# Sync-queue scheduling of the position-bias writes and reads around the switch from the attention loop to the expert loop

A Trainium2 kernel in raw Bass, reviewed for correctness before it was run.

## The reference

~~~python
import numpy as np
import jax
import jax.numpy as jnp
def _softmax(x, axis=-1):
    return jax.nn.softmax(x, axis=axis)
def _gelu(x):
    return jax.nn.gelu(x, approximate=True)
def _silu(x):
    return jax.nn.silu(x)
def _sigmoid(x):
    return jax.nn.sigmoid(x)
def _layernorm(x, axis=-1, eps=1e-05):
    m = jnp.mean(x, axis=axis, keepdims=True)
    v = jnp.var(x, axis=axis, keepdims=True)
    return (x - m) / jnp.sqrt(v + eps)
def _scatter_add(tgt, idx, src, axis=0):
    return tgt.at[idx].add(src)
def _segment_sum(src, seg, n):
    return jax.ops.segment_sum(src, seg, n)
kernel_name = 'mk_prb_d1_jaxref_r8_ee417d'
def setup_inputs(seed: int=0):
    np.random.seed(seed)
    _w = jnp.asarray
    def _L0_attn_setup():
        import jax, jax.numpy as jnp
        import numpy as np
        import math
        B, T, E, H, DQ, NB, MAXLEN = (4, 128, 128, 16, 64, 10, 128)
        NEG = -1000000000.0
        def _attn_forward(X, Wq, bq, Wk, Wv, Wproj, bproj, Wr, br, b_nd):
            b, t, e = X.shape
            maxlen = b_nd.shape[1]
            nb = b_nd.shape[0]
            h = H
            dq = Wq.shape[1] // h
            Q = (X @ Wq + bq).reshape(b, t, h, dq).transpose(0, 2, 1, 3)
            K = (X @ Wk).reshape(b, t, h, dq).transpose(0, 2, 1, 3)
            V = (X @ Wv).reshape(b, t, h, dq).transpose(0, 2, 1, 3)
            R = (X @ Wr + br).reshape(b, t, h, nb).transpose(0, 2, 1, 3)
            d = jnp.arange(t)[:, None] - jnp.arange(t)[None, :]
            valid = (d >= 0) & (d < maxlen)
            bias = jnp.where(valid, 0.0, NEG).astype(jnp.float32)
            D_ntT = jnp.where(valid[None, :, :], b_nd[:, jnp.clip(d, 0, maxlen - 1)], 0.0)
            extra = jnp.einsum('bhtn,ntp->bhtp', R, D_ntT)
            logits = jnp.einsum('bhtd,bhpd->bhtp', Q, K) / math.sqrt(dq) + bias + extra
            W = jax.nn.softmax(logits, axis=-1)
            A = jnp.einsum('bhtp,bhpd->bhtd', W, V)
            A = A.transpose(0, 2, 1, 3).reshape(b, t, h * dq)
            return A @ Wproj + bproj
        key = jax.random.key(seed)
        k = jax.random.split(key, 10)
        X = jax.random.normal(k[0], (B, T, E), jnp.float32)
        Wq = jax.random.normal(k[1], (E, H * DQ), jnp.float32) * (0.1 / math.sqrt(E))
        bq = jnp.zeros((H * DQ,), jnp.float32)
        Wk = jax.random.normal(k[2], (E, H * DQ), jnp.float32) * (0.2 / math.sqrt(E))
        Wv = jax.random.normal(k[3], (E, H * DQ), jnp.float32) * (1.0 / math.sqrt(E))
        Wproj = jax.random.normal(k[4], (H * DQ, E), jnp.float32) * (1.0 / math.sqrt(H * DQ))
        bproj = jnp.zeros((E,), jnp.float32)
        Wr = jax.random.normal(k[5], (E, H * NB), jnp.float32) * (0.1 / math.sqrt(E))
        br = jnp.zeros((H * NB,), jnp.float32)
        b_nd = jax.random.normal(k[6], (NB, MAXLEN), jnp.float32) * 0.2
        return dict(X=X, Wq=Wq, bq=bq, Wk=Wk, Wv=Wv, Wproj=Wproj, bproj=bproj, Wr=Wr, br=br, b_nd=b_nd)
    _L0_attn_in = _L0_attn_setup()
    def _L0_ffn_setup():
        import jax, jax.numpy as jnp
        import numpy as np
        TOP_K = 2
        key = jax.random.key(seed)
        ks = jax.random.split(key, 6)
        B, T, H, E, F = (2, 256, 128, 8, 512)
        s = 0.02
        return {'hidden_states': jax.random.normal(ks[0], (B, T, H), dtype=jnp.float32), 'router_w': jax.random.normal(ks[1], (E, H), dtype=jnp.float32) * s, 'w1': jax.random.normal(ks[2], (E, F, H), dtype=jnp.float32) * s, 'b1': jax.random.normal(ks[3], (E, F), dtype=jnp.float32) * s, 'w2': jax.random.normal(ks[4], (E, H, F), dtype=jnp.float32) * s, 'b2': jax.random.normal(ks[5], (E, H), dtype=jnp.float32) * s}
    _L0_ffn_in = _L0_ffn_setup()
    _d = {'L0_attn_X': _L0_attn_in['X'], 'L0_attn_Wq': _L0_attn_in['Wq'], 'L0_attn_bq': _L0_attn_in['bq'], 'L0_attn_Wk': _L0_attn_in['Wk'], 'L0_attn_Wv': _L0_attn_in['Wv'], 'L0_attn_Wproj': _L0_attn_in['Wproj'], 'L0_attn_bproj': _L0_attn_in['bproj'], 'L0_attn_Wr': _L0_attn_in['Wr'], 'L0_attn_br': _L0_attn_in['br'], 'L0_attn_b_nd': _L0_attn_in['b_nd'], 'L0_ffn_router_w': _L0_ffn_in['router_w'], 'L0_ffn_w1': _L0_ffn_in['w1'], 'L0_ffn_b1': _L0_ffn_in['b1'], 'L0_ffn_w2': _L0_ffn_in['w2'], 'L0_ffn_b2': _L0_ffn_in['b2']}
    _x0 = _d['L0_attn_X']
    _d['L0_attn_X'] = jax.random.normal(jax.random.fold_in(jax.random.key(seed), 1), (32, 256, 128), dtype=_x0.dtype)
    del _x0
    return _d
def reference(L0_attn_X, L0_attn_Wq, L0_attn_bq, L0_attn_Wk, L0_attn_Wv, L0_attn_Wproj, L0_attn_bproj, L0_attn_Wr, L0_attn_br, L0_attn_b_nd, L0_ffn_router_w, L0_ffn_w1, L0_ffn_b1, L0_ffn_w2, L0_ffn_b2):
    def _L0_attn_ref(X, Wq, bq, Wk, Wv, Wproj, bproj, Wr, br, b_nd):
        import jax, jax.numpy as jnp
        import numpy as np
        import math
        B, T, E, H, DQ, NB, MAXLEN = (4, 128, 128, 16, 64, 10, 128)
        NEG = -1000000000.0
        def _attn_forward(X, Wq, bq, Wk, Wv, Wproj, bproj, Wr, br, b_nd):
            b, t, e = X.shape
            maxlen = b_nd.shape[1]
            nb = b_nd.shape[0]
            h = H
            dq = Wq.shape[1] // h
            Q = (X @ Wq + bq).reshape(b, t, h, dq).transpose(0, 2, 1, 3)
            K = (X @ Wk).reshape(b, t, h, dq).transpose(0, 2, 1, 3)
            V = (X @ Wv).reshape(b, t, h, dq).transpose(0, 2, 1, 3)
            R = (X @ Wr + br).reshape(b, t, h, nb).transpose(0, 2, 1, 3)
            d = jnp.arange(t)[:, None] - jnp.arange(t)[None, :]
            valid = (d >= 0) & (d < maxlen)
            bias = jnp.where(valid, 0.0, NEG).astype(jnp.float32)
            D_ntT = jnp.where(valid[None, :, :], b_nd[:, jnp.clip(d, 0, maxlen - 1)], 0.0)
            extra = jnp.einsum('bhtn,ntp->bhtp', R, D_ntT)
            logits = jnp.einsum('bhtd,bhpd->bhtp', Q, K) / math.sqrt(dq) + bias + extra
            W = jax.nn.softmax(logits, axis=-1)
            A = jnp.einsum('bhtp,bhpd->bhtd', W, V)
            A = A.transpose(0, 2, 1, 3).reshape(b, t, h * dq)
            return A @ Wproj + bproj
        return _attn_forward(X, Wq, bq, Wk, Wv, Wproj, bproj, Wr, br, b_nd)
    def _L0_ffn_ref(hidden_states, router_w, w1, b1, w2, b2):
        import jax, jax.numpy as jnp
        import numpy as np
        TOP_K = 2
        x = hidden_states
        router_logits = jnp.einsum('bth,eh->bte', x, router_w)
        topk_values, topk_indices = jax.lax.top_k(router_logits, TOP_K)
        topk_weights = jax.nn.softmax(topk_values.astype(jnp.float32), axis=-1).astype(x.dtype)
        h1 = jnp.einsum('bth,efh->btef', x, w1) + b1
        h1 = jax.nn.gelu(h1, approximate=False)
        expert_outputs = jnp.einsum('btef,ehf->bteh', h1, w2) + b2
        gather_idx = topk_indices[..., None]
        topk_expert_outputs = jnp.take_along_axis(expert_outputs, gather_idx, axis=2)
        mixed_output = jnp.sum(topk_expert_outputs * topk_weights[..., None], axis=2)
        return mixed_output
    x = L0_attn_X
    xn = _layernorm(x, axis=-1)
    x = x + _L0_attn_ref(xn, L0_attn_Wq, L0_attn_bq, L0_attn_Wk, L0_attn_Wv, L0_attn_Wproj, L0_attn_bproj, L0_attn_Wr, L0_attn_br, L0_attn_b_nd) + _L0_ffn_ref(xn, L0_ffn_router_w, L0_ffn_w1, L0_ffn_b1, L0_ffn_w2, L0_ffn_b2)
    return x
_drawn_inputs = setup_inputs
def setup_inputs(seed=0):
    import zlib
    import numpy as np
    out = dict(_drawn_inputs(seed))
    spreads = {'L0_attn_bq': (0.0, 0.8), 'L0_attn_bproj': (0.0, 0.1), 'L0_attn_br': (0.0, 0.8)}
    factors = {'L0_attn_Wq': 8.0,
     'L0_attn_Wk': 8.0,
     'L0_attn_Wr': 6.967,
     'L0_attn_b_nd': 4.653,
     'L0_ffn_b1': 8.0,
     'L0_ffn_b2': 3.954}
    for name, (base, spread) in spreads.items():
        noise = np.random.default_rng([zlib.crc32(name.encode()), seed]).standard_normal(out[name].shape)
        drawn = base * np.exp(spread * noise) if base else spread * noise
        out[name] = jnp.asarray(drawn.astype(out[name].dtype))
    for name, factor in factors.items():
        out[name] = (out[name] * factor).astype(out[name].dtype)
    return out
~~~

## The kernel before

This version passed the check below.

Parts that the change does not touch are left out, as marked.

~~~python
from contextlib import ExitStack
import concourse.bass as bass
from concourse import mybir
ALU = mybir.AluOpType
ACT = mybir.ActivationFunctionType
AX_X = mybir.AxisListType.X
F32 = mybir.dt.float32
F32R = mybir.dt.float32r
U32 = mybir.dt.uint32
I32 = mybir.dt.int32
P = 128
BANK = 512
NEG = -1.0e9
BIG = 3.0e38
EPS = 1e-5
def at(start, size):
    return slice(start, start + size) if isinstance(start, int) else bass.ds(start, size)
def here(i, h, heads, start):
    return heads if h >= 0 else i > start
def wait_from(engine, semaphore, value):
    if value > 0:
        engine.wait_ge(semaphore, value)
def build(nc, X, Wq, bq, Wk, Wv, Wproj, bproj, Wr, br, b_nd, router_w, w1, b1, w2, b2, out):
    B, T, E = X.shape
    NB, WIN = b_nd.shape
    H = Wr.shape[1] // NB
    DQ = Wq.shape[1] // H
    NX, FF, _ = w1.shape
    TILES = B * T // P
    PAIRS = H // 2
    QUADS = H // 4
    FC = FF // P
    BLOCKS = B * T // BANK
    PER = BANK // P
    TOP = 2
    ROWS = BANK // 2
    RT = ROWS // P
    STEPS = B * T // ROWS
    PLACES = (TOP * B * T - NX) // ROWS + NX
    SURE = TOP * B * T // ROWS
    HALF = B // 2 + 2
    GROUPS = H // PER
    RS = 3 * PER * NB
    RP = 2 * PER * NB
    SCALE = 1.0 / float(DQ) ** 0.5
    PB = 8
    LB = 4
    ROWS_AHEAD = 4
    WEIGHTS = 3
    XR = 2
    assert E == P and WIN == P and T == 2 * P and 2 * DQ == P and FC == 4 and NX == 8 and H == 16 and B == 32
    ctx = ExitStack()
    with ctx:
# ... lines 54 to 61 left out
        def sem(name):
            return ctx.enter_context(nc.semaphore(name))
# ... lines 64 to 218 left out
        ps = ctx.enter_context(nc.psum_tensor("ps", [P, 8, BANK], F32))
        ROW = 2 * P
        skew = nc.dram_tensor("skew", [2 * H * P * ROW], F32)
        x_place = nc.dram_tensor("x_place", [PLACES * ROWS + ROWS, E], F32)
        y_place = nc.dram_tensor("y_place", [PLACES * ROWS, E], F32)
        w1_d = nc.dram_tensor("w1_d", [NX, P, RAW1], F32)
        w2_d = nc.dram_tensor("w2_d", [NX, P, ROW2], F32)
# ... lines 226 to 332 left out
        H_BANK, Y_BANK, XB_BANK = (0, 1, 2, 3), (4, 5), (7, 6)
        S_BANK, PT_BANK, KEY_BANK, HEAD_BANK, MISC_BANK = ((0, 1), (2, 3)), 4, 5, 6, 7
        Q_MEAN_BANK, K_MEAN_BANK, V_MEAN_BANK, WR_MEAN_BANK = (0, 1), (2, 3), (0, 1), 7
        UNITS = [(0, 0, "v", 0, 0, 0), (0, 1, "g", 2, 1, 0), (0, 2, "r", 0, 0, 1), (0, 3, "g", 3, 0, 0),
# ... lines 337 to 339 left out
        START = [(kind, k, t, 0) for _, _, kind, k, t, ahead in UNITS if ahead]
        POSITIONS_OWN = [(g, t) for _, _, kind, g, t, ahead in UNITS if kind == "g" and not ahead]
        POSITIONS_DVE = [(g, t) for _, place, kind, g, t, _ in UNITS if kind == "g" and place == 1]
        POSITIONS_AHEAD = [(g, t) for _, _, kind, g, t, ahead in UNITS if kind == "g" and ahead]
        LAG = 2
        COUNT_AT = 2
        TURN_AT = {4 * i + d: 2 * i + (d == 2) for i in range(NX // 2) for d in (1, 2)}
        ALL, UNIT_AT, TURN_UNIT = list(START), {}, []
        for i in range(B):
            for d, place_at, kind, k, t, ahead in UNITS:
                if ahead and i + 1 == B:
                    continue
                UNIT_AT.setdefault((4 * i + d, place_at), []).append(len(ALL))
                ALL.append((kind, k, t, i + ahead))
                if (d, place_at) == (1, 1) and i == COUNT_AT:
                    UNIT_AT[4 * i + d, 2] = [len(ALL)]
                    ALL.append(("c", 0, 0, i))
                if (d, place_at) in ((1, 1), (2, 1)) and 4 * i + d in TURN_AT:
                    UNIT_AT[4 * i + d, 4 - d] = [len(ALL)]
                    TURN_UNIT.append(len(ALL))
                    ALL.append(("w", TURN_AT[4 * i + d], 0, i))
        DS = 4 * B
        MOVES = (1, 3, 3, 3)
        def moves_from(q):
            at_q = [q + n for n in range(DS - q) for _ in range(MOVES[(q + n) % QUADS])]
            return at_q[:TILES * TOP]
        spread_at, fetch_at = moves_from(4 * 4 + 1), moves_from(4 * HALF + 1)
        assert spread_at[-1] < 4 * HALF - 3 and fetch_at[-1] < DS - 3
        rows_at = [spread_at[4 * j] for j in range(TILES // 2)]
        block_at = [fetch_at[8 * n + 7] for n in range(BLOCKS)]
        def add_at(n, later):
            own = QUADS * (2 * n + 2) + 1 if n + 1 < BLOCKS else 0
            return max(block_at[n] + 1 + later, own)
        def moves_at(table, q):
            return [m for m, at_q in enumerate(table) if at_q == q]
        def unit_taken(engine, n):
            kind, k, t, seq = ALL[n]
            if kind == "v":
                engine.wait_ge(val_made, 4 * seq + (2 * k + t + 1))
            elif kind == "r":
                engine.wait_ge(r_copied, seq + 1)
            elif kind == "g":
                engine.wait_ge(g_made[2 * k + t], seq + 1)
            elif kind == "w":
                engine.wait_ge(w_made, k + 1)
            else:
                engine.wait_ge(counts_taken, 1)
        block = ctx.enter_context(nc.Block())
        @block.sync
        def _(sp):
            x_v = X.rearrange("b (u p) e -> p (b u) e", p=P)
            def load_x(q):
                sp.dma_start(acc[:, 16 * q:16 * q + 16, :], x_v[:, 16 * q:16 * q + 16, :]).then_inc(x_in[q], 16)
            sp.dma_start(rw_r[:, :], router_w).then_inc(small_in, 16)
            sp.dma_start(b_r[:, :], b_nd).then_inc(small_in, 16)
            sp.dma_start(b1_r[:, :], b1.rearrange("e (c f) -> (e c) f", c=FC)).then_inc(small_in, 16)
            load_x(0)
            sp.dma_start(br_row[:, :], br.partition_broadcast(1)).then_inc(wr_in, 16)
            sp.dma_start(wr_r[:, :], Wr).then_inc(wr_in, 16)
            load_x(1)
            sp.dma_start(bq_row[:, :], bq.partition_broadcast(1)).then_inc(wq_in, 16)
            sp.dma_start(wqk_r[:, 0, :], Wq).then_inc(wq_in, 16)
            load_x(2)
            load_x(3)
            sp.dma_start(wqk_r[:, 1, :], Wk).then_inc(wk_in, 16)
            sp.dma_start(wv_r[:, :], Wv).then_inc(wv_in, 16)
            sp.wait_ge(fill_made, 1)
            sp.dma_start(skew_rows(0, 0, H, P, P, ROW),
                         fill[:, :].unsqueeze(1).broadcast_to([P, H, P])).then_inc(filled, 16)
            def write_unit(i, g, t):
                sp.wait_ge(g_made[2 * g + t], i + 1)
                wait_from(sp, skew_in[2 * g + t], i * 16)
                src = gst[:, 2 * (g % 2) + t, :].rearrange("p (h j) -> p h j", h=PER)
                sp.dma_start(skew_rows(t, PER * g, PER, 0, P, ROW), src).then_inc(skew_out[t], 16)
                if t == 1:
                    sp.dma_start(skew_rows(t, PER * g, PER, P, P, ROW), src).then_inc(skew_out[t], 16)
            def read_unit(i, g, t):
                sp.wait_ge(skew_out[t], (i * GROUPS + g + 1) * 16 * (t + 1))
                wait_from(sp, logit_made, i * PAIRS + 2 * (g + 1) - PAIRS)
                dst, src = extra[:, PER * g:PER * g + PER, t * P:(t + 1) * P], skew_rows(t, PER * g, PER, P - 1, P, ROW - 1)
                sp.dma_start(dst, src).then_inc(skew_in[2 * g + t], 16)
            def positions(i, units):
                for n, (g, t) in enumerate(units):
                    write_unit(i, g, t)
                    if n > 0:
                        read_unit(i, *units[n - 1])
                read_unit(i, *units[-1])
            def spread_weights(seq):
                par = seq % 2
                sp.wait_ge(r_low, seq + 1)
                for u in range(2 * GROUPS):
                    wait_from(sp, g_made[u], seq - 1)
                for s, part in enumerate((r_hi, r_hi, r_lo)):
                    for a in range(2):
                        sp.dma_start(rT[par][s * PER * NB:(s + 1) * PER * NB, :, a, :].bitcast(F32),
                                     part[a * PER * NB:(a + 1) * PER * NB, :].bitcast(F32).rearrange("p (k q) -> p k q", q=T)
                                     ).then_inc(r_in[par], 16)
            out_v = out.rearrange("b (u p) e -> p (b u) e", p=P)
            def store(n):
                sp.wait_ge(added, 2 * TOP * (n + 1))
                sp.wait_ge(attn_added, QUADS * (2 * n + 2))
                sp.dma_start(out_v[:, PER * n:PER * n + PER, :], acc[:, PER * n:PER * n + PER, :]).then_inc(out_done, 16)
            zeros = zero[:, :].unsqueeze(1).broadcast_to([P, RT, E])
            zero_v = x_place[:, :].rearrange("(n p r) e -> n p r e", p=P, r=RT)
            def zero_block(n):
                sp.dma_start(zero_v[n, :, :, :], zeros).then_inc(zeroed, 16)
            def zero_pads(experts_of):
                sp.wait_ge(owner_made, 1)
                for e in experts_of:
                    row = sp.value_load(pad_row[0:1, e:e + 1], min_val=0, max_val=PLACES * ROWS)
                    sp.dma_start(x_place[bass.ds(row, ROWS), :].rearrange("(p r) e -> p r e", r=RT), zeros).then_inc(zeroed, 16)
            def fetch_rows(n):
                wait_from(sp, spread[n % XR], n // XR * 128)
                sp.dma_start(xrow[:, n % XR, :, :], x_v[:, PER * n:PER * n + PER, :]).then_inc(xrow_in[n % XR], 16)
            def load_turn(e):
                if e >= 2:
                    sp.wait_ge(misc_psum, TURN_UNIT[e - 2] + 1)
                sp.dma_start(w_raw[:, e % 2, :].rearrange("f (c h) -> f c h", c=FC),
                             w1[e, :, :].rearrange("(c f) h -> f c h", c=FC)).then_inc(w_in[e % 2], 16)
            def store_turn(e):
                sp.wait_ge(w_made, e + 1)
                sp.dma_start(w1_d[e, :, 0:FF], w_turned[:, e % 2, :]).then_inc(w_out[e % 2], 16)
            def others(q):
                if q - 1 in TURN_AT:
                    store_turn(TURN_AT[q - 1])
                    if TURN_AT[q - 1] + 2 < NX:
                        load_turn(TURN_AT[q - 1] + 2)
                if q == 1:
                    load_turn(1)
                if q == 6:
                    sp.dma_start(w1_d[:, :, FF:RAW1].rearrange("e p c -> p e c"),
                                 b1T[:, :].rearrange("p (e c) -> p e c", c=FC)).then_inc(biases_put, 16)
                if q == 7:
                    sp.dma_start(w2_d[:, :, FF:ROW2].rearrange("e p c -> p e c"),
                                 b2.partition_broadcast(P)).then_inc(biases_put, 16)
                if 3 <= q < 3 + PLACES - SURE:
                    zero_block(SURE + q - 3)
                if 13 <= q < 16:
                    zero_pads(range(3 * (q - 13), min(3 * (q - 12), NX)))
                for n in range(BLOCKS):
                    if rows_at[2 * n] - 2 == q:
                        fetch_rows(n)
                    if block_at[n] + 4 == q:
                        store(n)
            def sequence(i, more=True):
                others(4 * i)
                write_unit(i, *POSITIONS_OWN[0])
                write_unit(i, *POSITIONS_OWN[1])
                if more:
                    spread_weights(i + 1)
                read_unit(i, *POSITIONS_OWN[0])
                read_unit(i, *POSITIONS_OWN[1])
                others(4 * i + 1)
                if i == HALF - 1:
                    first_rows(1)
                positions(i, POSITIONS_OWN[2:])
                others(4 * i + 2)
                if i == HALF - 1:
                    first_rows(2)
                if more:
                    positions(i + 1, POSITIONS_AHEAD[:2])
                    others(4 * i + 3)
                    if i == HALF - 1:
                        first_rows(3)
                    positions(i + 1, POSITIONS_AHEAD[2:])
                else:
                    others(4 * i + 3)
            spread_weights(0)
            sp.dma_start(w2_raw[:, :, :], w2.rearrange("e h f -> h e f")).then_inc(w2_in, 16)
            sp.dma_start(wproj[:, :, :], Wproj.rearrange("(k d) e -> d k e", d=P)).then_inc(proj_in, 16)
            sp.dma_start(bproj_bc[:, :], bproj.partition_broadcast(P)).then_inc(bproj_in, 16)
            load_turn(0)
            sp.wait_ge(filled, 16)
            write_unit(0, *POSITIONS_AHEAD[0])
            for e in range(0, NX, 2):
                sp.wait_ge(w2_made, e + 2)
                sp.dma_start(w2_d[e:e + 2, :, 0:FF].rearrange("e p c -> p e c"), w2t[:, e:e + 2, :]).then_inc(w2_put, 16)
            sp.wait_ge(w2_psum, NX)
            read_unit(0, *POSITIONS_AHEAD[0])
            positions(0, POSITIONS_AHEAD[1:])
            sp.wait_ge(small_made, 3)
            sp.wait_ge(zero_made, 1)
            expert = {}
            def first_weights(b):
                g = b % WEIGHTS
                wait_from(sp, w1_low, b - WEIGHTS + 1)
                e = expert[b] = sp.value_load(owner[0:1, b:b + 1], min_val=0, max_val=NX - 1)
                sp.dma_start(w1raw[:, g, :], w1_d[bass.ds(e, 1), :, :].rearrange("a p c -> p (a c)")
                             ).then_inc(w1raw_in[g], 16)
            def second_weights(b):
                g = b % WEIGHTS
                wait_from(sp, y_made, b - WEIGHTS + 1)
                sp.dma_start(w2b[:, g, :], w2_d[bass.ds(expert[b], 1), :, :].rearrange("a p c -> p (a c)")
                             ).then_inc(w2b_in[g], 16)
            xp_v = x_place[:, :].rearrange("(u p) e -> p u e", p=P)
            yp_v = y_place[:, :].rearrange("(u p) e -> p u e", p=P)
            def block_rows(b, v):
                wait_from(sp, xb_psum, b - (ROWS_AHEAD - 1))
                sp.dma_start(placed[:, v, 0:RT, :], xp_v[:, RT * b:RT * b + RT, :]).then_inc(rows_in[v], 16)
            def block_out(b, u):
                sp.wait_ge(y_made, b + 1)
                sp.dma_start(yp_v[:, RT * b:RT * b + RT, :], yrow[:, u, :, :]).then_inc(y_out[u], 16)
            def experts(b, u, v):
                if b + WEIGHTS < PLACES:
                    first_weights(b + WEIGHTS)
                if b + 3 < PLACES:
                    block_rows(b + 3, (v + 3) % ROWS_AHEAD)
                if b + 1 < PLACES:
                    second_weights(b + 1)
                if b > 0:
                    block_out(b - 1, 1 - u)
            def first_rows(d):
                if d == 1:
                    for u in range(2):
                        sp.wait_ge(w_out[u], NX // 2 * 16)
                    sp.wait_ge(biases_put, 32)
                    sp.wait_ge(w2_put, 16 * NX // 2)
                    for n in range(XR):
                        sp.wait_ge(spread[n], TILES * TOP // XR * 16)
                    first_weights(0)
                    block_rows(0, 0)
                elif d == 2:
                    first_weights(1)
                    block_rows(1, 1)
                else:
                    second_weights(0)
                    first_weights(2)
                    block_rows(2, 2)
            for i in range(HALF):
                sequence(i)
            for b in range(PLACES):
                experts(b, b % 2, b % ROWS_AHEAD)
            block_out(PLACES - 1, (PLACES - 1) % 2)
            for i in range(HALF, B):
                sequence(i, i + 1 < B)
            for n in range(BLOCKS):
                if block_at[n] + 4 >= DS:
                    store(n)
            sp.wait_ge(out_done, 16 * BLOCKS)
        XN_DVE = (5, 6, 8, 9, 11, 12, 14, 15)
        def xn_ready(engine, k):
            dve_blocks = sum(1 for b in XN_DVE if b <= k)
            if k in XN_DVE:
                engine.wait_ge(xn_dve, dve_blocks)
            else:
                engine.wait_ge(xn_pool, k + 1 - dve_blocks)
        @block.gpsimd
        def _(pool):
            nc.gpsimd.memset(ident[:, :], 0.0).then_inc(const_made, 1)
            nc.gpsimd.memset(flip[:, :], 0.0).then_inc(const_made, 1)
            nc.gpsimd.memset(ones[:, :], 1.0).then_inc(const_made, 1)
            nc.gpsimd.memset(minus[:, :], -1.0).then_inc(const_made, 1)
            pool.wait_ge(const_made, 4)
            nc.gpsimd.affine_select(out=ident[:, :], in_=ident[:, :], compare_op=ALU.not_equal, fill=1.0, base=0,
                                    pattern=[[-1, P]], channel_multiplier=1).then_inc(const_made, 1)
            nc.gpsimd.affine_select(out=flip[:, :], in_=flip[:, :], compare_op=ALU.not_equal, fill=1.0, base=1 - P,
                                    pattern=[[1, P]], channel_multiplier=1).then_inc(const_made, 1)
            nc.gpsimd.memset(rwT[:, :], 0.0).then_inc(rwT_zero, 1)
            nc.gpsimd.memset(fill[:, :], -NEG).then_inc(fill_made, 1)
            for t in (pick_hi, pick_lo):
                nc.gpsimd.memset(t[:, :, :], 0.0).then_inc(pick_zero, 1)
            nc.gpsimd.memset(group[:, :, :, :], 0.0).then_inc(pick_zero, 1)
            pool.wait_ge(pick_zero, 3)
            nc.gpsimd.affine_select(out=pick_hi[:, :, :], in_=pick_hi[:, :, :], compare_op=ALU.not_equal, fill=1.0, base=0,
                                    pattern=[[0, RS // NB], [-1, NB]], channel_multiplier=1).then_inc(pick_zero, 1)
            nc.gpsimd.affine_select(out=pick_lo[:, :, :], in_=pick_lo[:, :, :], compare_op=ALU.not_equal, fill=1.0, base=0,
                                    pattern=[[0, RS // NB], [-1, NB]], channel_multiplier=1).then_inc(pick_zero, 1)
            nc.gpsimd.affine_select(out=group[:, :, :, :], in_=group[:, :, :, :], compare_op=ALU.not_equal, fill=1.0, base=0,
                                    pattern=[[0, 3], [-1, PER], [0, NB]], channel_multiplier=1).then_inc(pick_made, 1)
            pool.wait_ge(pick_zero, 5)
            nc.gpsimd.memset(pick_hi[:, PER:2 * PER, :], 0.0).then_inc(pick_made, 1)
            nc.gpsimd.memset(pick_lo[:, 0:PER, :], 0.0).then_inc(pick_made, 1)
            nc.gpsimd.memset(pick_lo[:, 2 * PER:, :], 0.0).then_inc(pick_made, 1)
            nc.gpsimd.memset(zero[:, :], 0.0).then_inc(zero_made, 1)
            nc.gpsimd.memset(one[:, :], 1.0).then_inc(mask_made, 1)
            nc.gpsimd.memset(upto[:, :], 1.0).then_inc(mask_made, 1)
            nc.gpsimd.memset(keep[:, :], 1.0).then_inc(mask_made, 1)
            pool.wait_ge(mask_made, 3)
            nc.gpsimd.affine_select(out=upto[:, :], in_=upto[:, :], compare_op=ALU.is_ge, fill=0.0, base=0,
                                    pattern=[[-1, P]], channel_multiplier=1).then_inc(mask_made, 1)
            nc.gpsimd.affine_select(out=keep[:, P:2 * P], in_=keep[:, P:2 * P], compare_op=ALU.is_gt, fill=0.0, base=0,
                                    pattern=[[-1, P]], channel_multiplier=1).then_inc(mask_made, 1)
            nc.gpsimd.affine_select(out=keep[:, 2 * P:], in_=keep[:, 2 * P:], compare_op=ALU.is_ge, fill=0.0, base=0,
                                    pattern=[[1, P]], channel_multiplier=-1).then_inc(mask_made, 1)
            for e in range(NX):
                nc.gpsimd.memset(rank[:, e:e + 1], float(NX - e)).then_inc(scan_const, 1)
            nc.gpsimd.iota(numi[:, :], [[1, PLACES]], base=0, channel_multiplier=0).then_inc(scan_const, 1)
            nc.gpsimd.affine_select(out=lower[:, :], in_=ones[:, :], compare_op=ALU.is_gt, fill=0.0, base=0,
                                    pattern=[[1, P]], channel_multiplier=-1).then_inc(scan_const, 1)
            def norm_block(k):
                wait_from(pool, xnT_psum, k - 2)
                for n in range(PER):
                    ins = nc.gpsimd.tensor_scalar(xn[:, k % 3, n, :], acc[:, PER * k + n, :],
                                                  mean[:, PER * k + n:PER * k + n + 1],
                                                  rstd[:, PER * k + n:PER * k + n + 1],
                                                  ALU.subtract, ALU.mult)
                ins.then_inc(xn_pool, 1)
            def split_q(i, par):
                nc.gpsimd.tensor_tensor(xq[:, :], xnT[:, i * T:i * T + T], one[:, :].broadcast_to([P, T]),
                                        ALU.add).then_inc(xq_plain, 1)
                pool.wait_ge(xq_plain, i + 1)
                nc.gpsimd.tensor_copy(xq_hi[:, par, :], xq[:, :]).then_inc(xq_made, 1)
                pool.wait_ge(xq_made, 2 * i + 1)
                nc.gpsimd.tensor_tensor(xq_lo[:, par, :], xq[:, :], xq_hi[:, par, :].bitcast(F32),
                                        ALU.subtract).then_inc(xq_made, 1)
            def round_weights(seq):
                pool.wait_ge(r_copied, seq + 1)
                if seq > 0:
                    pool.wait_ge(r_in[(seq - 1) % 2], (seq + 1) // 2 * 96)
                nc.gpsimd.tensor_copy(r_hi[:, :], r_raw[:, :]).then_inc(r_high, 1)
                pool.wait_ge(r_high, seq + 1)
                nc.gpsimd.tensor_tensor(r_lo[:, :], r_raw[:, :], r_hi[:, :].bitcast(F32), ALU.subtract).then_inc(r_low, 1)
            pool.wait_ge(rstd_ready, 1)
            norm_block(0)
            norm_block(1)
            pool.wait_ge(xnT_made, 1)
            split_q(0, 0)
            norm_block(2)
            round_weights(0)
            norm_block(3)
            pool.wait_ge(rstd_ready, 2)
            norm_block(4)
            norm_block(7)
            pool.wait_ge(wv_centred, 2)
            nc.gpsimd.tensor_scalar(wv_hi[:, :], wv_r[:, :], 1.0, 1.0, ALU.mult, ALU.mult).then_inc(wv_split, 1)
            norm_block(10)
            norm_block(13)
            pool.wait_ge(wv_split, 1)
            nc.gpsimd.tensor_tensor(wv_lo[:, :], wv_r[:, :], wv_hi[:, :].bitcast(F32), ALU.subtract).then_inc(wv_split, 1)
            pool.wait_ge(xn_dve, len(XN_DVE))
            def add_bias(k):
                if k == 0:
                    pool.wait_ge(bproj_in, 16)
                x = acc[:, PER * k:PER * k + PER, :]
                nc.gpsimd.tensor_tensor(x, x, bproj_bc[:, :].unsqueeze(1).broadcast_to([P, PER, E]),
                                        ALU.add).then_inc(bproj_added, 1)
            table_x = x_place[:, :]
            table_y = y_place[:, :]
            def spread_row(m):
                n, tile, k = m // (PER * TOP), m // TOP, m % TOP
                if m == 0:
                    pool.wait_ge(route, 2)
                    pool.wait_ge(zeroed, (PLACES - SURE + NX) * 16)
                if m % 4 == 0:
                    pool.wait_ge(xrow_made, m // 4 + 1)
                nc.gpsimd.indirect_dma_start(table_x, bass.IndirectOffsetOnAxis(place[:, tile, k:k + 1], 0),
                                             xrow[:, n % XR, tile % PER, :], None).then_inc(spread[n % XR], 16)
            def fetch_row(m):
                n, t, k = m // (PER * TOP), m // TOP % PER, m % TOP
                if m == 0:
# ... lines 690 to 708 left out
            def sequence(i, par, start, heads=True, more=True):
                for d in range(QUADS if heads else LAG):
                    if d == 0 and heads and more:
                        wait_from(pool, s_psum, i * PAIRS)
# ... lines 713 to 732 left out
            for i in range(B):
                if i == HALF:
                    for b in range(PLACES):
                        split_weights(b, b % 2)
# ... lines 737 to 739 left out
        def _(act):
# ... lines 741 to 767 left out
            def weights(count, seq):
                act.wait_ge(misc_psum, count + 1)
                wait_from(act, r_low, seq)
                nc.scalar.copy(r_raw[:, :], ps[0:RP, MISC_BANK, :]).then_inc(r_copied, 1)
            def positions(count, seq, g, t):
                act.wait_ge(misc_psum, count + 1)
                wait_from(act, skew_out[t], (seq * GROUPS + g - 1) * 16 * (t + 1))
# ... lines 775 to 779 left out
            def unit(n):
# ... lines 781 to 785 left out
                elif kind == "w":
                    turned_weights(n, k)
                elif kind == "g" and (n < len(START) or (k, t) not in POSITIONS_DVE):
                    positions(n, seq, k, t)
            def keys(i, pair):
                act.wait_ge(key_psum, i * PAIRS + pair + 1)
# ... lines 792 to 794 left out
            def exponentials(i, pair, t):
                cols = slice(t * P, (t + 1) * P)
                act.wait_ge(logit0_made if t == 0 else logit_made, i * PAIRS + pair + 1)
                if t == 0:
                    wait_from(act, pT_psum, i * PAIRS + pair + 1 - PB // 2)
# ... lines 800 to 810 left out
            def sequence(i, start, heads=True, more=True):
                def units(d, place):
                    for n in UNIT_AT.get((4 * i + d, place), []):
                        unit(n)
                for d in range(QUADS if heads else LAG):
                    to_come = heads and (d + 1 < QUADS or more)
                    later = (i, 2 * (d + 1)) if d + 1 < QUADS else (i + 1, 0)
                    units(d, 0)
                    if to_come:
# ... lines 820 to 837 left out
            def experts(b, u):
                if b + 1 < PLACES:
                    if b == 0:
                        act.wait_ge(skew_out[1], (HALF * GROUPS + 1) * 32)
                    high_part(b + 1, 1 - u)
                for c in range(FC):
# ... lines 844 to 862 left out
            for k in range(4, BLOCKS):
                turned(k)
                if k % 4 == 1:
                    turned_logits(k // 4 - 1)
                if 0 < k - 4 < len(START):
                    unit(k - 4)
                if 7 <= k < 11:
# ... lines 870 to 876 left out
            for i in range(B):
                if i == HALF:
                    high_part(0, 0)
                    for b in range(PLACES):
# ... lines 881 to 884 left out
        def _(dve):
# ... lines 886 to 1087 left out
            def bias_sums(i, pair):
# ... lines 1089 to 1091 left out
                for t in range(2):
# ... lines 1093 to 1097 left out
                    for n in range(2):
                        h = 2 * pair + n
                        ins = nc.vector.tensor_tensor_reduce(
                            out=logit[:, h % LB, cols], in0=ps[:, b + n, cols], in1=extra[:, h, cols],
                            scale=1.0, scalar=BIG, op0=ALU.add, op1=ALU.min, accum_out=low[:, h % LB, t:t + 1])
                    ins.then_inc(logit0_made if t == 0 else logit_made, 1)
            def positions(n):
                _, g, t, seq = ALL[n]
                dve.wait_ge(misc_psum, n + 1)
# ... lines 1107 to 1113 left out
            def sequence(i, start, heads=True, more=True):
                for d in range(QUADS if heads else LAG):
                    q = QUADS * i + d
                    if here(i, d - 1, heads, start):
                        inverses(i, d - 1)
                    if heads:
# ... lines 1120 to 1122 left out
                        for n in UNIT_AT.get((q, 1), []):
                            if ALL[n][0] == "g":
                                positions(n)
                    if here(i, d - 1, heads, start):
                        copy_probs(i, 2 * (d - 1))
# ... lines 1128 to 1145 left out
            def add_heads(i, quad):
                dve.wait_ge(out_psum, i * QUADS + (quad + 1))
                wait_from(dve, attn_added, i * QUADS + quad)
                seq = i if quad >= 0 else i - 1
                dve.wait_ge(bproj_added, seq // 2 + 1)
                for later in range(TOP):
# ... lines 1152 to 1171 left out
            def low_x(b, u):
                dve.wait_ge(xb_high, b + 1)
                if b == 1:
                    dve.wait_ge(skew_out[1], (HALF * GROUPS + 1) * 32)
                wait_from(dve, hid_psum, (b - 1) * FC)
                nc.vector.tensor_tensor(xb_lo[u][:, :], ps[:, XB_BANK[u], 0:ROWS], xb_hi[u][:, :].bitcast(F32),
# ... lines 1178 to 1184 left out
            def experts(b, u, k):
                if b + 1 < PLACES:
                    low_x(b + 1, 1 - u)
                if b > 0:
                    block_y(b - 1, 1 - u, k if u == 1 else k - 1)
            for i in range(B):
                if i == HALF:
                    low_x(0, 0)
                    for b in range(PLACES):
# ... lines 1194 to 1203 left out
        def _(pe):
# ... lines 1205 to 1210 left out
            def column_sums(bank, weights, bias):
                cols = BANK if bank != WR_MEAN_BANK else H * NB
                mm = nc.tensor.matmul(ps[:, bank, 0:cols], ones[:, :], weights, start=True, stop=bias is None)
                if bias is not None:
# ... lines 1215 to 1248 left out
            def turn_x(b, v, turn):
                if b == 1:
                    pe.wait_ge(attn_added, HALF * QUADS - 2)
                pe.wait_ge(rows_in[v], 16 * turn + 16)
                wait_from(pe, xb_low, b - 1)
# ... lines 1254 to 1274 left out
            def experts(b, u, k, v, turn):
# ... lines 1276 to 1278 left out
                if b > 0:
                    expert_out(b - 1, 1 - u, k if u == 1 else k - 1)
            def unit(count):
                kind, n, tile, seq = ALL[count]
# ... lines 1283 to 1298 left out
                elif kind == "c":
                    pe.wait_ge(tally_made, 1)
                    nc.tensor.matmul(ps[:, MISC_BANK, 0:NX], lower[:, :], tally[:, :], start=True, stop=True)
                    mm = nc.tensor.matmul(ps[:, MISC_BANK, NX:2 * NX], ones[:, :], tally[:, :], start=True, stop=True)
                else:
                    pe.wait_ge(r_in[par], (seq // 2 + 1) * 96)
                    mm = nc.tensor.matmul(ps[:, MISC_BANK, :], rT[par][:, n // 2, n % 2, tile * P:(tile + 1) * P], basis[:, :],
# ... lines 1306 to 1337 left out
            def values(i, quad):
# ... lines 1339 to 1344 left out
                for pair in range(2):
                    for s in range(2):
                        q = slice(pair * T, (pair + 1) * T) if s == 0 else slice(pair * T + P, (pair + 1) * T)
                        p = slice(0, T) if s == 0 else slice(T, 3 * P)
                        for n in range(2):
                            hh = 4 * quad + 2 * pair + n
# ... lines 1351 to 1364 left out
            def sequence(i, start, heads=True, more=True):
                for d in range(QUADS if heads else LAG):
                    to_come = heads and (d + 1 < QUADS or more)
                    later = (i, 2 * (d + 1)) if d + 1 < QUADS else (i + 1, 0)
                    if to_come:
                        keys(*later)
# ... lines 1371 to 1417 left out
            for k in range(4, BLOCKS):
                turn(k)
                if k % 4 == 1:
                    router(k // 4 - 1)
                if 0 < k - 4 < len(START):
                    unit_taken(pe, k - 5)
                    unit(k - 4)
# ... lines 1425 to 1441 left out
            for i in range(B):
                if i == HALF:
                    unit_taken(pe, UNIT_AT[QUADS * HALF, 0][0] - 1)
                    turn_x(0, 0, 0)
                    pe.wait_ge(logit_made, HALF * PAIRS)
                    pe.wait_ge(pT_made, HALF * PAIRS - 2)
                    pe.wait_ge(key_made, HALF * PAIRS + 2)
                    for b in range(PLACES):
                        experts(b, b % 2, b // 2, b % ROWS_AHEAD, b // ROWS_AHEAD)
# ... lines 1451 to 1454 left out
_INS = ['L0_attn_X', 'L0_attn_Wq', 'L0_attn_bq', 'L0_attn_Wk', 'L0_attn_Wv', 'L0_attn_Wproj', 'L0_attn_bproj',
        'L0_attn_Wr', 'L0_attn_br', 'L0_attn_b_nd', 'L0_ffn_router_w', 'L0_ffn_w1', 'L0_ffn_b1', 'L0_ffn_w2', 'L0_ffn_b2']
_OUTS = [((32, 256, 128), 'float32')]
def kernel(**inputs):
# ... lines 1459 to 1464 left out
    for name in _INS:
        a = _np.ascontiguousarray(inputs[name])
        arrays[f"in_{name}_dram"] = a
        args.append(nc.dram_tensor(f"in_{name}_dram", a.shape, _mybir.dt.from_np(a.dtype), kind="ExternalInput").ap())
    for i, (shape, dtype) in enumerate(_OUTS):
        dt = _mybir.dt.from_np(_np.dtype(dtype))
        args.append(nc.dram_tensor(f"out_{i}_dram", shape, dt, kind="ExternalOutput").ap())
    build(nc, *args)
    r = _run(nc, [arrays], core_ids=[0])
    got = tuple(r.results[0][f"out_{i}_dram"] for i in range(len(_OUTS)))
    return got[0]
~~~

## The change

At the end of sequence `HALF - 1`, the sync queue prepares position-bias units of sequence `HALF` and then enters its trips of `experts`. The change issues only the writes to `skew` there. It moves the matching reads into `extra` to the first trips of `experts`, one per trip, because nothing needs them until sequence `HALF` begins. The expert weight and row loads of trip 0 are then not held up behind the reads' waits on `skew_out` and `logit_made`.

~~~diff
--- before.py
+++ after.py
@@ -500,9 +500,13 @@
                     positions(i + 1, POSITIONS_AHEAD[:2])
                     others(4 * i + 3)
                     if i == HALF - 1:
                         first_rows(3)
-                    positions(i + 1, POSITIONS_AHEAD[2:])
+                    if i == HALF - 1:
+                        for g, t in POSITIONS_AHEAD[2:]:
+                            write_unit(HALF, g, t)
+                    else:
+                        positions(i + 1, POSITIONS_AHEAD[2:])
                 else:
                     others(4 * i + 3)
             spread_weights(0)
             sp.dma_start(w2_raw[:, :, :], w2.rearrange("e h f -> h e f")).then_inc(w2_in, 16)
@@ -545,8 +549,10 @@
                 if b + 3 < PLACES:
                     block_rows(b + 3, (v + 3) % ROWS_AHEAD)
                 if b + 1 < PLACES:
                     second_weights(b + 1)
+                if b < len(POSITIONS_AHEAD) - 2:
+                    read_unit(HALF, *POSITIONS_AHEAD[2 + b])
                 if b > 0:
                     block_out(b - 1, 1 - u)
             def first_rows(d):
                 if d == 1:
~~~

## The check

The check is the build for the chip, then a run in the instruction-level simulator with its race detector on. The run must end, and the outputs must be finite and agree with the reference within bounds. The ways it can end:

A. it passes
B. a data race: two accesses to the same memory (SBUF, PSUM or DRAM) that nothing orders, a PSUM bank conflict among them
C. a semaphore race: a wait that different increments can meet, or an increment or clear that is not ordered with a wait and can change what the wait sees
D. deadlock or hang: instructions wait on each other for ever, whether the build finds the cycle, the simulator stops, or the run times out
E. NaN or inf turns up in an output or on the way
F. wrong values: finite, but they differ from the reference by more than the check allows
G. a read of memory that was never written or still holds another tile's data, or an access out of bounds
H. the build refuses the kernel: no space, an operand or instruction that the hardware rules do not allow, or a check of the builder such as low-precision accumulation
I. the chip stops the program with an error

## The review, before the run

**Which units move.** There are `2 * GROUPS` = 8 units (g, t). The visible part of `UNITS` gives own units (2,1) and (3,0) first. `skew_out[t]` is counted as `(i * GROUPS + g + 1) * 16 * (t + 1)`, so units of one t must be written in order of g. That makes (0,0), (0,1), (1,0), (1,1) and (2,0) the ahead units, and leaves (3,1) for `POSITIONS_OWN[2:]`. `POSITIONS_AHEAD[2:]` therefore holds three units, most likely (1,0), (1,1), (2,0). With three units and two values of t, at least two share a semaphore.

**`skew_out[0]`, the place to trust least.** `positions` used to run write (1,0), write (1,1), read (1,0), write (2,0), read (1,1), read (2,0). Read (1,0) begins with `sp.wait_ge(skew_out[t], (i * GROUPS + g + 1) * 16 * (t + 1))`. The sync queue had therefore seen 74 * 16 = 1184 before it issued write (2,0). The same holds on every other path: own units alternate t, and each is waited for before the next write of its t. At most one unit per t was ever in flight.

The new code issues (1,0), (1,1) and (2,0) with no wait on `skew_out` between them. (1,0) takes `skew_out[0]` from 1168 to 1184, and (2,0) takes it to 1200. In `experts(0)`, read (1,0) waits for 1184 while both DMAs may be open.

Each DMA adds its 16 in parts as its engines finish. Increments from (2,0) can thus stand in for missing ones from (1,0). The Trainium skill's page "DMA: Bandwidth & Descriptors" says two DMAs in flight on one semaphore let such a wait pass early, and that sharing a queue does not order their completion.

**Is (2,0) ordered after (1,0) some other way?**
- `g_made[4]` comes from the positions step. On ACT that waits for `(seq * GROUPS + g - 1) * 16 * (t + 1)` = 73 * 16 = 1168, which covers only (0,0). If DVE makes this unit, its wait is hidden but presumably the same.
- `skew_in[4] >= HALF * 16` concerns the previous sequence's read.
- Before the first deferred read, `experts(0)` waits for `w1_low >= 1`, which concerns expert weights. `block_rows(3)` and `second_weights(1)` wait for nothing that early.

None of these closes it. ACT's wait for unit (3,0) of sequence `HALF` is also 74 * 16, and it lost the same guarantee.

The rest of the code is careful here: `skew_in` has one semaphore per unit, `rows_in`, `w1raw_in` and `y_out` have one per slot, and `zeroed`, `biases_put` and `w2_put` are waited for by total.

**The data behind it.** If the wait passes early, the read of `skew` for (1,0) is unordered with its write. A detector could report this as a DRAM race. In simulated time the write has probably landed long before, so wrong values are unlikely.

**Checked and found safe.**
- `skew_out[1]`: only (1,1) is open, and its read waits for 74 * 32. The expert-entry waits of 73 * 32 in ACT and DVE are still covered by read (0,1) in `positions(i + 1, POSITIONS_AHEAD[:2])`.
- `gst` slots: (2,0) reuses slot 0 of (0,0), and its maker waits on completed writes, not on reads.
- `extra`: reads need `logit_made` of 140 for g = 1 and 142 for g = 2. DVE completes all 144 of the earlier sequences before its expert loop.
- Deadlock: makers of `g_made` do not need the deferred reads, and `extra` of sequence `HALF` is used only after the expert loop.
- Counts: `len(POSITIONS_AHEAD) - 2` = 3, so trips 0, 1 and 2 of 71 issue each read once. `skew_in` still reaches `(HALF + 1) * 16` before the next writes.
- `skew` regions: each t and head has its own rows, so the grouped writes do not overlap.
- Shapes, dtypes, PSUM and numerics are unchanged.

Chances: A 0.12, B 0.09, C 0.74, D 0.02, E 0.005, F 0.01, G 0.005, H 0.005, I 0.005.

Forecast: C

## The result

The version failed with a semaphore race.

~~~text
SemaphoreRace: SP (I-1668) waits for semaphore $214 skew_out0 >= 1184, which can be met by SP (I-1638) (incremented it to 1184) and also by SP (I-1645) (incremented it to 1200): on hardware the wait may pass after either.
~~~

## The repair

A later version passed the same check. Against the failing version:

~~~diff
--- before.py
+++ after.py
@@ -496,20 +496,20 @@
                 others(4 * i + 2)
                 if i == HALF - 1:
                     first_rows(2)
                 if more:
                     positions(i + 1, POSITIONS_AHEAD[:2])
                     others(4 * i + 3)
                     if i == HALF - 1:
                         first_rows(3)
                     if i == HALF - 1:
-                        for g, t in POSITIONS_AHEAD[2:]:
-                            write_unit(HALF, g, t)
+                        write_unit(HALF, *POSITIONS_AHEAD[2])
+                        write_unit(HALF, *POSITIONS_AHEAD[3])
                     else:
                         positions(i + 1, POSITIONS_AHEAD[2:])
                 else:
                     others(4 * i + 3)
             spread_weights(0)
             sp.dma_start(w2_raw[:, :, :], w2.rearrange("e h f -> h e f")).then_inc(w2_in, 16)
             sp.dma_start(wproj[:, :, :], Wproj.rearrange("(k d) e -> d k e", d=P)).then_inc(proj_in, 16)
             sp.dma_start(bproj_bc[:, :], bproj.partition_broadcast(P)).then_inc(bproj_in, 16)
             load_turn(0)
@@ -544,20 +544,24 @@
                 sp.wait_ge(y_made, b + 1)
                 sp.dma_start(yp_v[:, RT * b:RT * b + RT, :], yrow[:, u, :, :]).then_inc(y_out[u], 16)
             def experts(b, u, v):
                 if b + WEIGHTS < PLACES:
                     first_weights(b + WEIGHTS)
                 if b + 3 < PLACES:
                     block_rows(b + 3, (v + 3) % ROWS_AHEAD)
                 if b + 1 < PLACES:
                     second_weights(b + 1)
-                if b < len(POSITIONS_AHEAD) - 2:
-                    read_unit(HALF, *POSITIONS_AHEAD[2 + b])
+                if b == 0:
+                    read_unit(HALF, *POSITIONS_AHEAD[2])
+                    write_unit(HALF, *POSITIONS_AHEAD[4])
+                if b == 1:
+                    read_unit(HALF, *POSITIONS_AHEAD[3])
+                    read_unit(HALF, *POSITIONS_AHEAD[4])
                 if b > 0:
                     block_out(b - 1, 1 - u)
             def first_rows(d):
                 if d == 1:
                     for u in range(2):
                         sp.wait_ge(w_out[u], NX // 2 * 16)
                     sp.wait_ge(biases_put, 32)
                     sp.wait_ge(w2_put, 16 * NX // 2)
                     for n in range(XR):
~~~

## Which parts matter

Each of these was run through the same check:

- only the part of the repair at lines 505 to 506 (from `for g, t in POSITIONS_AHEAD[2:]:`) of the failing version: deadlocked ("DeadlockException: Deadlock detected! / simulate(): machine quiescent with 6 timeline(s) still parked — deadlock: /   core 0 I-14953: parked on SemWait { wait: SyncWait { sync_type: semaphore, id: 180, ant_name: Some("y_out1"), wait_mode: sem_ge_imm, wait_value: Some(16), wait_reg: None }, receive_overhead_ns: 7 }")
- only the part of the repair at lines 553 to 554 (from `if b < len(POSITIONS_AHEAD) - 2:`) of the failing version: failed with a semaphore race, as before

## Why

**The fault.** The lines are `for g, t in POSITIONS_AHEAD[2:]:` with `write_unit(HALF, g, t)`, which issue all the writes together and leave the reads to `experts`. Each t=0 write adds 16 to the one semaphore `skew_out[0]`. `read_unit` waits for a running total: `sp.wait_ge(skew_out[t], (i * GROUPS + g + 1) * 16 * (t + 1))`.

With `B` = 32, `HALF` = 18, and `GROUPS` = 4. The read of unit (1,0) of sequence 18 waits for (72 + 1 + 1) * 16 = 1184. The write of (1,0) brings the count to 1184 and the write of (2,0) brings it to 1200. These are the three numbers in the message: the wait is I-1668, the two increments are I-1638 and I-1645, and all three belong to SP.

Before the change, `positions` put read (1,0), with its wait, ahead of write (2,0). SP did not start the second DMA until the first had delivered all 16. After the change both writes are issued at the end of sequence `HALF - 1`, and the wait for 1184 comes only in the expert loop. A DMA delivers its 16 in parts, so parts from (2,0) can stand in for missing parts of (1,0). The threshold no longer identifies which write has finished.

**The repair.** It has two halves that depend on each other.

- At the end of the sequence, only `POSITIONS_AHEAD[2]` and `[3]` are written. This removes the second open t=0 write. That the repaired version passes fits [2] = (1,0), [3] = (1,1) and [4] = (2,0), although the full `UNITS` table is left out.
- In trip 0 of `experts`, `write_unit(HALF, *POSITIONS_AHEAD[4])` follows `read_unit(HALF, *POSITIONS_AHEAD[2])`. The read's wait for 1184 therefore precedes the write that leads to 1200. Read [4], waiting for 1200, comes in trip 1.

This cures the fault and does more than satisfy the check: at most one t=0 write is open at a time, as in `positions`. Unit (1,1) may stay open meanwhile because it counts on `skew_out[1]`.

**What the part runs show.** With only the `experts` half, all three writes are still issued early, and the version fails with a semaphore race as before. The calls added in the expert loop leave the early write of [4] in place, so the read of [2] still waits for 1184 with two t=0 writes open.

With only the first half, nothing writes [4] before it is read. The old line reads it in trip 2, where SP waits for 1200 on a count that stops at 1184. The next write of t=0, unit (3,0), stands later in SP's own order, in sequence `HALF`. In trip 2, `read_unit` stands before `block_out(b - 1, 1 - u)`, which is `block_out(1, 1)`, the first increment of `y_out[1]`. The printed waiter, parked on `y_out1` for 16, is waiting for that transfer. SP cannot reach it because it is held at the read. The printed line does not name the waiter's engine, and SP's own parked wait is not printed, so this placement comes from code order.

**Not settled.** Bringing the read of [4] forward from trip 2 to trip 1 is a scheduling choice, and a read in trip 2 after the repaired write was not run. Giving each unit its own semaphore, as `skew_in` has, would also separate the counts, but was not run.

## On a chip

It could do harm: the wait may pass while part of the (1,0) write is still missing, and `extra` would then take stale rows of `skew` for the position bias of sequence `HALF`. The Trainium skill's page "DMA: Bandwidth & Descriptors" reports stale reads on trn2 when two DMAs in flight share a semaphore. How likely it is here is not shown, since other SP waits stand between the writes and the read.

## The review in hindsight

The review named the fault, the letter and the exact pair of values. The deciding step was comparing the old order, where "Read (1,0) begins with" its wait before write (2,0), with the new one, and then computing 1184 and 1200. It next looked for another ordering through `g_made[4]`, `skew_in[4]` and the waits in `experts(0)`, and found none.

One claim probably goes too far: ACT's wait for unit (3,0) "lost the same guarantee". ACT makes that unit in sequence `HALF`, after the expert loop. By trip 2 SP has waited for 1200, and it issues the weight loads of later blocks after that. Such loads probably order ACT behind both writes, though the lines that would prove it are left out. The tool's one message names only SP's wait.

## What to carry to other kernels

When waits are moved later so that transfers can be issued together, list which DMAs on each shared semaphore can then be open at once. A wait for a running total identifies one DMA only if no later DMA on that semaphore can add to the count before that DMA has finished. Keep the wait between the two issues, or wait for the total of everything open. When moving an issue, keep it ahead of its paired wait in the same queue: half of this repair left a wait with no producer and deadlocked.
